# A change to a kernel

A Trainium2 kernel in raw Bass. Each change is traced through the code before it is run; then its result is given, and at the end why.

## The inputs

From the reference program:

~~~python
kernel_name = 'mk_gps_d1_gnn_r8_305a37'
~~~

The reference program's inputs, by name, type and shape:

~~~text
x: float32 [12500, 256]
src: int32 [200000]
dst: int32 [200000]
L0_gnn_weight: float32 [256, 256]
L0_gnn_attn_l: float32 [4, 64]
L0_gnn_attn_r: float32 [4, 64]
L0_mix_Wq: float32 [256, 256]
L0_mix_Wk: float32 [256, 256]
L0_mix_Wv: float32 [256, 256]
L0_mix_Wm: float32 [256, 256]
L0_mix_W1: float32 [512, 512]
L0_mix_W2: float32 [512, 256]
L0_mix_g1: float32 [256]
L0_mix_b1: float32 [256]
L0_mix_g2: float32 [256]
L0_mix_b2: float32 [256]
L0_ffn_sW1: float32 [256, 256]
L0_ffn_sb1: float32 [256]
L0_ffn_sW2: float32 [256, 128]
L0_ffn_sb2: float32 [128]
L0_ffn_sW3: float32 [128, 256]
L0_ffn_sb3: float32 [256]
L0_ffn_eW1: float32 [4, 256, 128]
L0_ffn_eb1: float32 [4, 128]
L0_ffn_eW2: float32 [4, 128, 64]
L0_ffn_eb2: float32 [4, 64]
L0_ffn_eW3: float32 [4, 64, 256]
L0_ffn_eb3: float32 [4, 256]
L0_ffn_gW: float32 [256, 4]
L0_ffn_gb: float32 [4]
~~~

## The kernel

This version passes the check below. Parts that the changes do not touch are left out, as marked.

~~~python
from contextlib import ExitStack
import concourse.bass as bass
from concourse import mybir
F32 = mybir.dt.float32
F32R = mybir.dt.float32r
I32 = mybir.dt.int32
ALU = mybir.AluOpType
ACT = mybir.ActivationFunctionType
AXX = mybir.AxisListType.X
N_NODES = 12500
C = 256
HEADS, HEAD_CH = 4, 64
MIX_HEADS, MIX_CH = 8, 32
EXPERTS, TOPK = 4, 2
LN_EPS, ATT_EPS = 1e-5, 1e-6
P = 128
R = 125
T = 4
GR = R * T
NG = N_NODES // GR
CK = C // P
BANK = 512
XT_W = C + HEADS
XA_W = XT_W + HEADS
KX_W = C + 2
W_AT, W_TOTAL = {}, 0
# ... lines 27 to 30 left out
def gps_layer(nc, A):
    ctx = ExitStack()
    with ctx:
        def sb(name, shape, dt=F32, stack=ctx):
            return stack.enter_context(nc.sbuf_tensor(name, shape, dt))
        sems = {}
        def sem(name):
            if name not in sems:
                sems[name] = ctx.enter_context(nc.semaphore("s_" + name))
            return sems[name]
        def need(eng, name, count):
            if not (isinstance(count, int) and count <= 0):
                eng.wait_ge(sem(name), count)
# ... lines 44 to 51 left out
        ident = sb("ident", [P, P])
        w_hi = sb("w_hi", [P, W_TOTAL], F32R)
        w_lo = sb("w_lo", [P, W_TOTAL], F32R)
        gate_w = sb("gate_w", [P, CK, P], F32R)
        out_bias = sb("out_bias", [P, C], F32R)
# ... lines 57 to 63 stand in the diff
        b2_bc = sb("b2_bc", [R, C])
        h_bias = sb("h_bias", [P, 4])
# ... lines 66 to 68 left out
        e2_bias = sb("e2_bias", [P, 2])
        gate_bias = sb("gate_bias", [P, 1])
# ... lines 71 to 77 stand in the diff
        mv = [sb(f"mv_{n}", [R, T, 2]) for n in "xmyzv"]
        rs = [sb(f"rs_{n}", [R, T]) for n in "xmyzv"]
        nm = [sb(f"nm_{n}", [R, T]) for n in "xmyzv"]
# ... lines 81 to 96 stand in the diff
        b1_col = sb("b1_col", [P, CK], stack=ctx1)
        gw_raw = sb("gw_raw", [P, CK, EXPERTS], stack=ctx1)
        ob_raw = sb("ob_raw", [P, C], stack=ctx1)
        ob_hi = sb("ob_hi", [P, C], F32R, stack=ctx1)
        w2_nmean = sb("w2_nmean", [P, 4], stack=ctx1)
        head_mask = sb("head_mask", [P, P], stack=ctx1)
        xn1 = [sb(f"xn1_{n}", [R, T, C], stack=ctx1) for n in range(2)]
# ... lines 104 to 109 left out
        k_lo = [sb(f"k_lo{n}", [R, T, C], F32R, stack=ctx1) for n in range(2)]
        xts = [sb(f"xts{n}", [R, T, XA_W], stack=ctx1) for n in range(2)]
        kx = sb("kx", [P, CK, KX_W], stack=ctx1)
# ... lines 113 to 128 stand in the diff
        h_lo = sb("h_lo", [P, 4, GR], F32R)
        z_hi = sb("z_hi", [P, CK, GR], F32R)
        z_lo = sb("z_lo", [P, CK, GR], F32R)
        s1_hi = sb("s1_hi", [P, 2, GR], F32R)
        s1_lo = sb("s1_lo", [P, 2, GR], F32R)
        e1_hi = sb("e1_hi", [P, 4, GR], F32R)
        e1_lo = sb("e1_lo", [P, 4, GR], F32R)
        s2_hi = sb("s2_hi", [P, GR], F32R)
# ... lines 137 to 143 stand in the diff
        soft_s = sb("soft_s", [R, 2, T])
        cmpb = sb("cmpb", [R, T, EXPERTS, 2, EXPERTS])
        rank = sb("rank", [R, T, EXPERTS])
# ... lines 147 to 153 stand in the diff
            return psum[:, b, 0:GR] if n is None else psum[:, b:b + n, 0:GR]
        def rowt(b, j, w=C):
            return psum[0:R, b + j // 2, (j % 2) * C:(j % 2) * C + w]
        def rows4(b):
            return psum[0:R, b:b + 2, :].rearrange("p b (j n) -> p (b j) n", j=2)
        def wslice(t, name, chunk, lo=0, n=None):
            at, cols = W_AT[name]
            at += chunk * cols + lo
            return t[:, at:at + (cols if n is None else n)]
        def split_mm(pe, out, w, x, first, last):
            (wh, wl), (xh, xl) = w, x
            pe.matmul(out, wh, xh, start=first, stop=False)
            pe.matmul(out, wh, xl, start=False, stop=False)
            return pe.matmul(out, wl, xh, start=False, stop=last)
        block = ctx.enter_context(nc.Block())
        def steps(eng, step, first, last):
            turns = (last - first) // 2
            with eng.Fori(first, first + 2 * turns, 2) as i:
                step(i, first % 2)
                step(i + 1, (first + 1) % 2)
            for i in range(first + 2 * turns, last):
                step(i, i % 2)
        def dma16(v, par):
            return 16 * (v // 2 + 1) if isinstance(v, int) else 8 * (v - par) + 16
        def load_idx(sp, v, par):
            sp.dma_start(idx[par][:, 0, :], src_rows[v]).then_inc(sem(f"idx{par}"), 16)
            sp.dma_start(idx[par][:, 1, :], dst_rows[v]).then_inc(sem(f"idx{par}"), 16)
        def wr(name, chunks):
            at, cols = W_AT[name]
# ... lines 183 to 211 left out
        for at in (0, 32, 64):
# ... lines 213 to 221 left out
        def _(sp):
            def load_x(v, par, prefix):
                sp.dma_start(xb[par][:], x_rows[v]).then_inc(sem(f"{prefix}{par}"), 16)
            load_x(0, 0, "x")
# ... lines 226 to 253 stand in the diff
                    load_idx(sp, i + 2, par)
                if c:
                    need(sp, "out", i - 1)
                    sp.dma_start(out_rows[i - 2], xmid[par][:]).then_inc(sem(f"st{par}"), 16)
                if a and more:
                    need(sp, "t", i + 1)
                    load_x(i + 2, par, "y")
# ... lines 261 to 268 left out
        def _(pe):
            def transposes(src, b, done):
                for c in range(CK):
                    for j in range(T):
                        last = pe.transpose(psum[:, b + c, j * R:(j + 1) * R], src[:, j, c * P:(c + 1) * P],
                                            ident[0:R, 0:R])
                last.then_inc(sem(done), 1)
# ... lines 276 to 297 left out
            def p1_kx(v, par, pair, first=False, last=False):
# ... lines 299 to 307 left out
                if pair == 1:
                    end.then_inc(sem("kx"), 1)
            def phase1(v, par, kx=True, more=True):
                p1_k(v, par)
                if more:
                    p1_transpose(v + 1, 1 - par)
                for pair in range(2):
# ... lines 315 to 320 stand in the diff
            phase1(0, 0, kx=False)
            phase1(1, 1)
            steps(pe, phase1, 2, NG - 1)
# ... lines 324 to 327 left out
            for o in range(4):
                for c in range(CK):
# ... lines 330 to 346 stand in the diff
            last.then_inc(sem("p1_pe"), 1)
            def w1_part(half, o, b, x):
                for c in range(CK):
                    k = 2 * half + c
# ... lines 351 to 362 stand in the diff
                if c:
                    need(pe, *(("s1_relu", 2 * (i - 1)), ("e1_relu", 4 * (i - 2) + 1))[pair])
                for j in (2 * pair, 2 * pair + 1):
                    for k in range(4):
# ... lines 367 to 373 stand in the diff
                    need(pe, "y", i - 1)
                    transposes(row_n, 0, "mt")
                    w1_part(0, 2, 6, xT)
# ... lines 377 to 383 left out
                        need(pe, "y", i - 1)
                    transposes(row_z, 0, "zt")
# ... lines 386 to 395 stand in the diff
                        need(pe, "h_relu", 4 * (i - 1) + 1)
                    else:
# ... lines 398 to 404 left out
                    hidden("sW1", 0, 0, 5, zT).then_inc(sem("s1_mm"), 1)
                    hidden("sW1", 0, 1, 0, zT).then_inc(sem("s1_mm"), 1)
                    need(pe, "lts", i - 1)
# ... lines 408 to 420 stand in the diff
                    for e in range(EXPERTS):
                        if e == 3:
                            need(pe, "l_read", i - 1)
                        hidden("eW1", 2 * e, 0, 1 + e, zT).then_inc(sem("e1_mm"), 1)
                if a:
                    need(pe, "q", i + 1)
                    for j in range(T):
                        for q in range(CK):
                            last = pe.matmul(psum[0:R, 6, j * MIX_HEADS:(j + 1) * MIX_HEADS], tile(qf, q, j),
                                             ksum_h[:, q, :], start=q == 0, stop=q == CK - 1)
                    last.then_inc(sem("den"), 1)
# ... lines 432 to 453 stand in the diff
                    for q in range(2):
                        need(pe, "e1_lo", 2 * (i - 2) + q + 1)
                        for m in range(2):
                            e = 2 * q + m
# ... lines 458 to 467 stand in the diff
                    for j in range(T):
                        for q in range(CK):
                            last = split_mm(pe, rowt(6, j), (tile(z_hi, q, j), tile(z_lo, q, j)),
# ... lines 471 to 478 left out
                    w1_part(0, 1, 5, xT)
                if c:
                    need(pe, "s2_lo", i - 1)
# ... lines 482 to 488 stand in the diff
                            need(pe, "e2_lo", i - 1)
                        for q in range(2):
                            last = split_mm(pe, out, (tile(h_hi, q, j), tile(h_lo, q, j)),
# ... lines 492 to 498 stand in the diff
            phase2(NG, NG % 2, a=False)
            phase2(NG + 1, (NG + 1) % 2, a=False, b=False)
        @block.scalar
        def _(act):
            def normalize(out, src, which, done):
                for j in range(T):
                    last = act.activation(out[:, j, :], src(j), ACT.Identity,
                                          bias=nm[which][:, j:j + 1], scale=rs[which][:, j:j + 1])
                last.then_inc(sem(done), 1)
# ... lines 508 to 512 left out
            def p1_copyT(v, par):
                need(act, "x1t", v + 1)
                need(act, "xt_mm", 2 * (v - 1))
                act.activation(x1T_hi[par][:], colT(0, 2), ACT.Copy).then_inc(sem("x1T_hi"), 1)
            def phase1(v, par, more=2):
                need(act, "k_mm", v + 1)
                need(act, "k_split", v)
                act.activation(kf[:], rows4(2), ACT.Exp).then_inc(sem("k_exp"), 1)
                if more >= 1:
                    p1_copyT(v + 1, 1 - par)
                for pair in range(2):
                    need(act, "xt_mm", 2 * v + pair + 1)
                    if pair == 0:
                        need(act, f"tab{par}", 2 * dma16(v - 2, par))
                    act.activation(xts[par][:, 2 * pair:2 * pair + 2, :], psum[0:R, 4:6, 0:XA_W],
                                   ACT.Copy).then_inc(sem("xts"), 1)
                if more >= 2:
                    p1_norm(v + 2, par)
# ... lines 531 to 537 left out
            for v in range(NG - 3, NG):
# ... lines 539 to 544 left out
                if v == NG - 1:
                    for c in range(CK):
                        act.activation(wslice(w_hi, "W1", 2 + c), wslice(w_raw, "W1", 2 + c), ACT.Identity,
# ... lines 548 to 555 stand in the diff
            def relu_split(out, hi, b, bias, count, mm, done):
                need(act, mm, count)
                act.activation(out, colT(b), ACT.Relu, bias=bias)
# ... lines 559 to 565 stand in the diff
                if c:
# ... lines 567 to 577 stand in the diff
                    if b:
                        relu_split(relu[0][:, o, :], h_hi[:, o, :], 4 + o, h_bias[:, o:o + 1],
                                   4 * (i - 1) + o + 1, "h_mm", "h_relu")
                    if c and o == 0:
                        need(act, "zt", i - 1)
                        act.activation(z_hi[:], colT(0, 2), ACT.Copy).then_inc(sem("z_hi"), 1)
                if b:
                    need(act, "e1_lo", 2 * (i - 2))
# ... lines 586 to 594 stand in the diff
                    need(act, "s2_lo", i - 2)
                    for o in range(2):
                        relu_split(relu[2][:, o, :], s1_hi[:, o, :], 5 if o == 0 else 0, s1_bias[:, o:o + 1],
# ... lines 598 to 601 left out
                if a:
                    need(act, "q_mm", i + 1)
                    need(act, "qz", i)
                    act.activation(qf[:], colT(6, 2), ACT.Exp).then_inc(sem("q_exp"), 1)
                if c:
                    for e in range(EXPERTS):
                        if e == 0:
                            need(act, *(("h_lo", 2 * (i - 1) + 1) if b else ("e2_lo", i - 2)))
                        if e == 2:
                            need(act, *(("h_lo", 2 * (i - 1) + 2) if b else ("e1_lo", 2 * (i - 2))))
                        relu_split(relu[e // 2][:, e % 2, :], e1_hi[:, e, :], 1 + e, e1_bias[:, e:e + 1],
                                   4 * (i - 2) + e + 1, "e1_mm", "e1_relu")
# ... lines 614 to 625 stand in the diff
                if c:
                    need(act, "s1_lo", i - 1)
                    relu_split(relu[2][:, 0, :], s2_hi[:], 4, s2_bias[:, 0:1], i - 1, "s2_mm", "s2_relu")
# ... lines 629 to 634 left out
                    act.activation(h_hi[:, 0:2, :], relu[0][:], ACT.Copy).then_inc(sem("e2_hi"), 1)
                if a:
                    need(act, "rs_m", i + 1)
# ... lines 638 to 644 stand in the diff
            phase2(NG, NG % 2, a=False)
            phase2(NG + 1, (NG + 1) % 2, a=False, b=False)
        @block.vector
        def _(dve):
            tt, ts, stt = dve.tensor_tensor, dve.tensor_scalar, dve.scalar_tensor_tensor
            def stats(which, tiles, src):
                for j in tiles:
                    dve.bn_stats(bn[which % 4][:, j, :], src(j))
            def aggregate(which, done):
                dve.drain()
                for j in range(T):
                    last = dve.bn_aggr(mv[which][:, j, :], bn[which % 4][:, j, :])
                last.then_inc(sem(done), 1)
# ... lines 658 to 677 left out
            tt(wx_lo[:], wx_raw[:], wx_hi[:], ALU.subtract).then_inc(sem("w_split1"), 1)
            p1_stats(1, 1)
            def p1_lowT(v, par):
                need(dve, "x1T_hi", v + 1)
                tt(x1T_lo[par][:], colT(0, 2), x1T_hi[par][:], ALU.subtract).then_inc(sem("x1T"), 1)
            def phase1(v, par, more=2):
                if more >= 2:
                    p1_stats(v + 2, par)
                need(dve, "kx", v - 1)
                need(dve, "xn1", v + 1)
                if isinstance(v, int) and v < 2:
                    need(dve, "xr_ones", 1)
                dve.tensor_copy(xr_hi[par][:, :, 0:C], xn1[par][:]).then_inc(sem("xr_hi"), 1)
                need(dve, "k_exp", v + 1)
                ts(kf[:], kf[:], 1.0, None, ALU.min)
                if more >= 1:
                    p1_lowT(v + 1, 1 - par)
                dve.drain()
                stt(kf[:], rows4(2), 1.0, kf[:], ALU.add, ALU.max).then_inc(sem("kf"), 1)
                dve.drain()
                dve.tensor_copy(k_hi[par][:], kf[:]).then_inc(sem("k_hi"), 1)
# ... lines 699 to 703 left out
            def small_constants():
# ... lines 705 to 710 left out
                for e in range(EXPERTS):
                    tt(gate_sel[:, e // 2, e % 2 * HEAD_CH:(e % 2 + 1) * HEAD_CH],
                       ident[:, e:e + 1].broadcast_to([P, HEAD_CH]),
                       ident[:, 32 + e:33 + e].broadcast_to([P, HEAD_CH]), ALU.add)
# ... lines 715 to 722 stand in the diff
                    dve.tensor_copy(out_bias[at:at + EXPERTS + 1, :], ob_raw[at:at + EXPERTS + 1, :])
                dve.tensor_copy(ob_hi[64:64 + EXPERTS + 1, :], ob_raw[64:64 + EXPERTS + 1, :])
                dve.reduce_sum(w2_nmean[:], w2, AXX)
                dve.drain()
                ts(w2_nmean[:], w2_nmean[:], -1.0 / C, None, ALU.mult).then_inc(sem("w2_mean"), 1)
                tt(gate_w[:, :, EXPERTS:2 * EXPERTS], gw_raw[:], gate_w[:, :, 0:EXPERTS], ALU.subtract)
                tt(out_bias[64:64 + EXPERTS + 1, :], ob_raw[64:64 + EXPERTS + 1, :], ob_hi[64:64 + EXPERTS + 1, :],
                   ALU.subtract)
# ... lines 731 to 737 stand in the diff
                            wslice(w_hi, "W2", k), ALU.add, ALU.subtract)
                if n == 2:
# ... lines 740 to 746 stand in the diff
                else:
# ... lines 748 to 753 stand in the diff
            per = MIX_HEADS // CK
            for q in range(CK):
# ... lines 756 to 762 stand in the diff
            tt(g_lo[:], psum[:, 5, :].rearrange("p (q n) -> p q n", q=CK), g_hi[:],
               ALU.subtract).then_inc(sem("g_split"), 1)
            dve.nop().then_inc(sem("p1_dve"), 1)
            def soft_chain_in(i, par, a, c):
# ... lines 767 to 774 left out
                if c:
                    tt(soft[:, 0, :, :], lt[:, :, 0:EXPERTS], soft[:, 0, :, :], ALU.add).then_inc(sem("l_read"), 1)
# ... lines 777 to 782 left out
                tt(s, s, m.unsqueeze(3).broadcast_to(s.shape), ALU.subtract).then_inc(sem("soft_sub"), 1)
            def soft_views(a, c):
                lo, hi = (0 if c else 1), (2 if a else 1)
# ... lines 786 to 807 left out
                dve.reduce_sum(rank[:], cmpb[:].rearrange("p t e n j -> p t e (n j)"), AXX)
# ... lines 809 to 815 stand in the diff
                dve.drain()
                dve.reciprocal(top_s[:], top_s[:])
                dve.drain()
                tt(top_e[:], top_e[:], top_s[:].unsqueeze(2).broadcast_to([R, T, EXPERTS]), ALU.mult)
                dve.drain()
# ... lines 821 to 828 stand in the diff
                dve.drain()
                dve.reciprocal(rden[:], rden[:])
# ... lines 831 to 843 stand in the diff
                for h in range(HEADS):
                    for j in range(T):
# ... lines 846 to 849 left out
                        else:
                            last = stt(gnn[:, j, :], part, al, gnn[:, j, :], ALU.mult, ALU.add)
# ... lines 852 to 858 stand in the diff
                if b:
                    graph_layer(i - 1, 1 - par)
# ... lines 861 to 869 stand in the diff
                if c:
                    compare(i)
                if a:
# ... lines 873 to 875 left out
                    stt(qf[:], colT(6, 2), 1.0, qf[:], ALU.add, ALU.max).then_inc(sem("q"), 1)
# ... lines 877 to 886 left out
                if a:
                    need(dve, "dx", i + 1)
                    tt(qf[:], qf[:], colT(6, 2), ALU.mult).then_inc(sem("q_den"), 1)
# ... lines 890 to 893 left out
                if a:
                    need(dve, "qz_hi", i + 1)
                    tt(z_lo[:], qf[:], z_hi[:], ALU.subtract).then_inc(sem("qz"), 1)
                if c:
                    need(dve, "e2_relu", 2 * (i - 1))
                    need(dve, "gb", i - 1)
                    tt(relu[0][:], relu[0][:], colT(4, 2), ALU.mult).then_inc(sem("e2g"), 1)
                if b:
                    need(dve, "rs_y", i)
                    need(dve, f"st{1 - par}", dma16(i - 3, 1 - par))
                    for j in range(T):
# ... lines 905 to 919 stand in the diff
                    tt(xmid[1 - par][:], xmid[1 - par][:], base[:], ALU.add).then_inc(sem("xmid"), 1)
# ... lines 921 to 929 left out
                if c:
                    need(dve, "out_mm", i - 1)
                    tt(xmid[par][:], xmid[par][:], rows4(2), ALU.add).then_inc(sem("out"), 1)
# ... lines 933 to 939 stand in the diff
            phase2(NG - 1, (NG - 1) % 2, more=False)
            phase2(NG, NG % 2, a=False)
            phase2(NG + 1, (NG + 1) % 2, a=False, b=False)
        @block.gpsimd
        def _(pool):
            ptt, pts = pool.tensor_tensor, pool.tensor_scalar
            def rstd(which, mvs, count, done, plus_one=None):
# ... lines 947 to 954 left out
                ptt(nm[which][:], nmean[which][:], rs[which][:], ALU.mult).then_inc(sem(done), 1)
# ... lines 956 to 959 left out
            pool.affine_select(out=ident[:], in_=ident[:], compare_op=ALU.not_equal, fill=1.0, base=0,
                               pattern=[[-1, P]], channel_multiplier=1).then_inc(sem("ident"), 1)
# ... lines 962 to 965 left out
            pool.memset(out_bias[:].bitcast(F32), 0.0).then_inc(sem("zeroed"), 1)
# ... lines 967 to 974 left out
            def phase1(v, par, more=True):
                if more:
                    p1_rstd(v + 2, par)
                need(pool, "xr_hi", v + 1)
                need(pool, "kx", v - 1)
                ptt(xr_lo[par][:, :, 0:C], xn1[par][:], xr_hi[par][:, :, 0:C], ALU.subtract).then_inc(sem("x_split"), 1)
                need(pool, "k_hi", v + 1)
                ptt(k_lo[par][:], kf[:], k_hi[par][:], ALU.subtract).then_inc(sem("k_split"), 1)
# ... lines 983 to 1007 stand in the diff
                        idx[par][:, 1, j:j + 1], 0)).then_inc(sem("gath"), 16)
                    pool.indirect_dma_start(ag[par][:, j, :], None, table_al.ap(), bass.IndirectOffsetOnAxis(
                        idx[par][:, 0, j:j + 1], 0)).then_inc(sem("gath"), 16)
            def low(out, src, hi, done):
                ptt(out, src, hi, ALU.subtract).then_inc(sem(done), 1)
            def phase2(i, par, a=True, b=True, c=True, more=True):
                if a:
                    gathers(par)
                if b:
                    for n in range(2):
                        need(pool, "h_relu", 4 * (i - 1) + 2 * n + 2)
                        low(h_lo[:, 2 * n:2 * n + 2, :], relu[n][:], h_hi[:, 2 * n:2 * n + 2, :], "h_lo")
                if c:
                    need(pool, "s1_relu", 2 * (i - 1))
                    low(s1_lo[:], relu[2][:], s1_hi[:], "s1_lo")
                if b:
                    need(pool, "t", i)
                    need(pool, "gnn", i)
                    bv = base[:].rearrange("p j (h d) -> p j h d", h=HEADS)
                    ptt(bv, bv, gnn[:].unsqueeze(2).broadcast_to([R, T, HEADS, HEAD_CH]),
                        ALU.add).then_inc(sem("base"), 1)
                if c:
                    for n in range(2):
                        need(pool, "e1_relu", 4 * (i - 2) + 2 * n + 2)
                        low(e1_lo[:, 2 * n:2 * n + 2, :], relu[n][:], e1_hi[:, 2 * n:2 * n + 2, :], "e1_lo")
                if a and more:
                    rs_of_x(i + 1, 1 - par)
                if b:
                    need(pool, "y", i - 1)
                    rstd(LY, "mv_y", i, "rs_y")
                if c:
                    need(pool, "s2_relu", i - 1)
                    low(s2_lo[:], relu[2][:, 0, :], s2_hi[:], "s2_lo")
                if a:
                    need(pool, "m_norm", i)
                    rstd(LM, "mv_m", i + 1, "rs_m")
                if b:
# ... lines 1045 to 1051 stand in the diff
            steps(pool, phase2, 3, NG - 1)
            phase2(NG - 1, (NG - 1) % 2, more=False)
# ... lines 1054 to 1073 left out
~~~

## The check

Each version is built for the chip and then run in the instruction-level simulator with its race detector on. The run must end, and the outputs must be finite and agree with the reference within bounds. A version can fail by a data race, a semaphore race, a deadlock, NaN or inf, wrong values, a read of memory that it has not written, or a refusal by the build. The simulator fills memory that was never written with NaN and refuses most reads of bytes that still belong to an earlier tile. The race detector takes semaphore waits and drains, with what follows from them, as order. Queue order serves between TensorE's matmuls and transposes, except in the row-tile case below; on another engine it does not order a compute instruction's write after an earlier compute instruction's read, whatever the distance. It also counts as data races, when nothing orders them, two engines on one PSUM bank and 32-partition quadrant, reads included; two matmuls from different row tiles of one tiling mode into one bank and quadrant; and two Pool instructions in which different Q7 cores both read or both write the same 16 partitions, the cores being counted from each operand's start partition. A wait on an engine's compute instruction covers its earlier compute instructions. Most reads of SBUF or PSUM bytes last written under another tensor's name are refused, padding included.

## Change 1, to the kernel above

~~~diff
--- before.py
+++ after.py
@@ -57,7 +57,6 @@
         gate_sel = sb("gate_sel", [P, 2, P], F32R)
         ksum_h = sb("ksum_h", [P, CK, MIX_HEADS])
         den_sel = sb("den_sel", [P, CK, P], F32R)
-        den_rows = sb("den_rows", [R, T, P])
         g_hi = sb("g_hi", [P, CK, C], F32R)
         g_lo = sb("g_lo", [P, CK, C], F32R)
         g2_bc = sb("g2_bc", [R, C])
@@ -71,7 +70,7 @@
         beats = sb("beats", [R, EXPERTS, 2, EXPERTS])
         neg_half = sb("neg_half", [R, T])
         eps = sb("eps", [R, T])
-        gate_rows = sb("gate_rows", [R, T, P])
+        scale_rows = sb("scale_rows", [R, T, P])
         rs1 = [sb(f"rs1_{n}", [R, T]) for n in range(2)]
         xb = [sb(f"xb{n}", [R, T, C]) for n in range(2)]
         bn = [sb(f"bn_{n}", [R, T, 6]) for n in "xmyz"]
@@ -81,16 +80,22 @@
         veps = [sb(f"veps_{n}", [R, T]) for n in "xmyzv"]
         nmean = [sb(f"nmean_{n}", [R, T]) for n in "xmyzv"]
         LX, LM, LY, LZ = (0, 4), 1, 2, 3
+        ctx0 = ExitStack()
+        wk_raw = sb("wk_raw", [P, CK, C], stack=ctx0)
+        wx_raw = sb("wx_raw", [P, CK, XA_W], stack=ctx0)
+        attn_bc = sb("attn_bc", [P, 2, C], stack=ctx0)
+        attn_prod = sb("attn_prod", [P, 2, CK, C], stack=ctx0)
+        ctx0.close()
+        row_n = sb("row_n", [R, T, C])
+        xT_hi = sb("xT_hi", [P, CK, GR], F32R)
+        xT_lo = sb("xT_lo", [P, CK, GR], F32R)
+        idx = [sb(f"idx{n}", [R, 2, T], I32) for n in range(2)]
         ctx1 = ExitStack()
         w_raw = sb("w_raw", [P, W_TOTAL], stack=ctx1)
-        wk_raw = sb("wk_raw", [P, CK, C], stack=ctx1)
         wk_hi = sb("wk_hi", [P, CK, C], F32R, stack=ctx1)
         wk_lo = sb("wk_lo", [P, CK, C], F32R, stack=ctx1)
-        wx_raw = sb("wx_raw", [P, CK, XA_W], stack=ctx1)
         wx_hi = sb("wx_hi", [P, CK, XA_W], F32R, stack=ctx1)
         wx_lo = sb("wx_lo", [P, CK, XA_W], F32R, stack=ctx1)
-        attn_bc = sb("attn_bc", [P, 2, C], stack=ctx1)
-        attn_prod = sb("attn_prod", [P, 2, CK, C], stack=ctx1)
         wv = sb("wv", [P, CK, C], stack=ctx1)
         wm = sb("wm", [P, CK, C], stack=ctx1)
         g1_col = sb("g1_col", [P, CK], stack=ctx1)
@@ -113,16 +118,13 @@
         kxT = sb("kxT", [P, CK, C], stack=ctx1)
         kvT = sb("kvT", [P, CK, P], stack=ctx1)
         ctx1.close()
-        row_n = sb("row_n", [R, T, C])
         row_z = sb("row_z", [R, T, C])
         base = sb("base", [R, T, C])
         xmid = [sb(f"xmid{n}", [R, T, C]) for n in range(2)]
-        xT_hi = sb("xT_hi", [P, CK, GR], F32R)
-        xT_lo = sb("xT_lo", [P, CK, GR], F32R)
         qf = sb("qf", [P, CK, GR])
         rden = sb("rden", [R, T, MIX_HEADS])
         rden_hi = sb("rden_hi", [R, T, MIX_HEADS], F32R)
-        rdenT = sb("rdenT", [P, GR], F32R)
+        scaleT = sb("scaleT", [P, GR], F32R)
         mT_hi = sb("mT_hi", [P, CK, GR], F32R)
         mT_lo = sb("mT_lo", [P, CK, GR], F32R)
         h_hi = sb("h_hi", [P, 4, GR], F32R)
@@ -137,7 +139,6 @@
         s2_lo = sb("s2_lo", [P, GR], F32R)
         relu = [sb(f"relu{n}", [P, 2, GR]) for n in range(3)]
         logits = sb("logits", [P, GR])
-        idx = [sb(f"idx{n}", [R, 2, T], I32) for n in range(2)]
         xg = [sb(f"xg{n}", [R, T, XT_W]) for n in range(2)]
         ag = [sb(f"ag{n}", [R, T, HEADS]) for n in range(2)]
         soft = sb("soft", [R, 2, T, 4])
@@ -147,7 +148,6 @@
         top_e = sb("top_e", [R, T, EXPERTS])
         top_s = sb("top_s", [R, T])
         top_hi = sb("top_hi", [R, T, EXPERTS], F32R)
-        gateT = sb("gateT", [P, GR], F32R)
         gnn = sb("gnn", [R, T, HEAD_CH])
         psum = ctx.enter_context(nc.psum_tensor("psum", [P, 8, BANK], F32))
         def colT(b, n=None):
@@ -226,28 +226,29 @@
             for to, of in first_loads:
                 sp.dma_start(to, of).then_inc(sem("w_first"), 16)
             load_x(1, 1, "x")
+            need(sp, "xn1", 1)
+            load_x(2, 0, "x")
             need(sp, "zeroed", 1)
             for to, of in later_loads:
                 sp.dma_start(to, of, allow_slow_non_contiguous=True).then_inc(sem("w_later"), 16)
-            def phase1(v, par, more=True):
-                if more:
-                    need(sp, "xn1", v + 1)
-                    load_x(v + 2, par, "x")
+            def phase1(v, par):
+                if not isinstance(v, int) or v + 3 < NG:
+                    need(sp, "xn1", v + 2)
+                    load_x(v + 3, 1 - par, "x")
+                elif v + 2 < NG:
+                    need(sp, "xn1", v + 2)
+                    load_x((v + 3) % 2, (v + 3) % 2, "y")
+                    load_idx(sp, (v + 3) % 2, (v + 3) % 2)
                 need(sp, "xts", 2 * (v + 1))
                 sp.dma_start(xt_rows[v], xts[par][:, :, 0:XT_W]).then_inc(sem(f"tab{par}"), 16)
                 sp.dma_start(al_rows[v], xts[par][:, :, XT_W:XA_W]).then_inc(sem(f"tab{par}"), 16)
-            steps(sp, phase1, 0, NG - 3)
-            for v in range(NG - 3, NG):
-                phase1(v, v % 2, more=v + 2 < NG)
-            need(sp, "xn1", NG)
-            load_x(0, 0, "y")
-            load_x(1, 1, "y")
+            steps(sp, phase1, 0, NG - 5)
+            for v in range(NG - 5, NG):
+                phase1(v, v % 2)
             need(sp, "tab0", 32 * ((NG + 1) // 2))
             need(sp, "tab1", 32 * (NG // 2))
             sp.nop().then_inc(sem("tables"), 1)
             enter_phase2(sp)
-            load_idx(sp, 0, 0)
-            load_idx(sp, 1, 1)
             def phase2(i, par, a=True, c=True, more=True):
                 if a and more:
                     need(sp, "gath", 128 * (i + 1))
@@ -315,6 +316,20 @@
                     p1_table(v, par, pair)
                     if kx:
                         p1_kx(v - 1, 1 - par, pair, first=isinstance(v, int) and v == 1)
+            def hidden(name, chunk, o, b, x, n=CK):
+                for c in range(n):
+                    last = split_mm(pe, colT(b), (wslice(w_hi, name, chunk + c, o * P, P),
+                                                  wslice(w_lo, name, chunk + c, o * P, P)),
+                                    (x[0][:, c, :], x[1][:, c, :]), c == 0, c == n - 1)
+                return last
+            def p2_transpose_x(i):
+                need(pe, "x_norm", i + 1)
+                transposes(row_n, 2, "xt2")
+            def p2_q(i):
+                need(pe, "xT", i + 1)
+                for q in range(CK):
+                    last = hidden("Wq", 0, q, 6 + q, (xT_hi, xT_lo))
+                last.then_inc(sem("q_mm"), 1)
             need(pe, "ident", 1)
             p1_transpose(0, 0)
             need(pe, "w_split1", 1)
@@ -330,17 +345,21 @@
                     last = pe.matmul(psum[:, 0, o:o + 1], wslice(w_raw, "W1", 2 + c, o * P, P), b1_col[:, c:c + 1],
                                      start=c == 0, stop=c == CK - 1)
             last.then_inc(sem("hb_mm"), 1)
+            p2_transpose_x(0)
             need(pe, "kxs", 1)
+            need(pe, "xts", 2 * NG)
             for c in range(CK):
                 for q in range(CK):
-                    last = pe.transpose(psum[:, 2 + c, q * P:(q + 1) * P], kx[:, q, c * P:(c + 1) * P], ident[:])
+                    last = pe.transpose(psum[:, 4 + c, q * P:(q + 1) * P], kx[:, q, c * P:(c + 1) * P], ident[:])
             last.then_inc(sem("kxt_mm"), 1)
             need(pe, "kxT", 1)
             for q in range(CK):
                 for c in range(CK):
-                    last = pe.matmul(psum[:, 4, q * P:(q + 1) * P], wv[:, c, q * P:(q + 1) * P],
+                    last = pe.matmul(psum[:, 1, q * P:(q + 1) * P], wv[:, c, q * P:(q + 1) * P],
                                      kxT[:, c, q * P:(q + 1) * P], start=c == 0, stop=c == CK - 1)
             last.then_inc(sem("kv_mm"), 1)
+            need(pe, "w_lo", 2)
+            p2_q(0)
             need(pe, "kvT", 1)
             for q in range(CK):
                 last = pe.matmul(psum[:, 5, q * C:(q + 1) * C], kvT[:, q, :], wm[:, q, :], start=True, stop=True)
@@ -351,12 +370,6 @@
                     last = split_mm(pe, colT(b), (wslice(w_hi, "W1", k, o * P, P), wslice(w_lo, "W1", k, o * P, P)),
                                     (x[0][:, c, :], x[1][:, c, :]), k == 0, k == 3)
                 return last
-            def hidden(name, chunk, o, b, x, n=CK):
-                for c in range(n):
-                    last = split_mm(pe, colT(b), (wslice(w_hi, name, chunk + c, o * P, P),
-                                                  wslice(w_lo, name, chunk + c, o * P, P)),
-                                    (x[0][:, c, :], x[1][:, c, :]), c == 0, c == n - 1)
-                return last
             def w2_pair(i, pair, c):
                 if pair == 0:
                     need(pe, "h_lo", 2 * i)
@@ -367,7 +380,7 @@
                         last = split_mm(pe, rowt(0, j), (tile(h_hi, k, j), tile(h_lo, k, j)),
                                         (wslice(w_hi, "W2", k), wslice(w_lo, "W2", k)), k == 0, k == 3)
                 last.then_inc(sem("w2"), 1)
-            def phase2(i, par, a=True, b=True, c=True):
+            def phase2(i, par, a=True, b=True, c=True, started=False):
                 xT, mT, zT = (xT_hi, xT_lo), (mT_hi, mT_lo), (z_hi, z_lo)
                 if b:
                     need(pe, "m_norm", i)
@@ -386,10 +399,9 @@
                 if b:
                     for o in range(2, 4):
                         w1_part(1, o, 4 + o, mT).then_inc(sem("h_mm"), 1)
-                if a:
-                    need(pe, "x_norm", i + 1)
+                if a and not started:
                     need(pe, "out", i - 2)
-                    transposes(row_n, 2, "xt2")
+                    p2_transpose_x(i)
                 if c:
                     need(pe, "zT", i - 1)
                     if b:
@@ -408,13 +420,10 @@
                     for j in range(T):
                         last = pe.transpose(psum[0:R, 4, j * P:(j + 1) * P], logits[:, j * R:(j + 1) * R], ident[:])
                     last.then_inc(sem("ltt"), 1)
-                if a:
-                    need(pe, "xT", i + 1)
+                if a and not started:
                     if b:
                         need(pe, "h_relu", 4 * (i - 1) + 4)
-                    for q in range(CK):
-                        last = hidden("Wq", 0, q, 6 + q, xT)
-                    last.then_inc(sem("q_mm"), 1)
+                    p2_q(i)
                 if c:
                     if not a:
                         need(pe, "out", i - 2)
@@ -432,22 +441,22 @@
                 for pair in range(2):
                     if b:
                         w2_pair(i, pair, c)
-                    if a and pair == 0:
-                        need(pe, "den_rows", i + 1)
+                    if pair == 0:
+                        if c:
+                            need(pe, "gate_rows", i - 1)
+                        if a:
+                            need(pe, "den_rows", i + 1)
+                        elif b:
+                            need(pe, "h_relu", 4 * (i - 1) + 4)
                         for j in range(T):
-                            last = pe.transpose(psum[:, 7, j * R:(j + 1) * R], den_rows[:, j, :], ident[0:R, 0:R])
-                        last.then_inc(sem("dt"), 1)
+                            last = pe.transpose(psum[:, 7, j * R:(j + 1) * R], scale_rows[:, j, :], ident[0:R, 0:R])
+                        last.then_inc(sem("scale_t"), 1)
                     if a and pair == 1:
-                        need(pe, "rdenT", i + 1)
+                        need(pe, "scaleT", i + 1)
                         for q in range(CK):
-                            last = pe.matmul(colT(6 + q), den_sel[:, q, :], rdenT[:], start=True, stop=True)
+                            last = pe.matmul(colT(6 + q), den_sel[:, q, :], scaleT[:], start=True, stop=True)
                         last.then_inc(sem("dx"), 1)
                 if c:
-                    need(pe, "gate_rows", i - 1)
-                    need(pe, "s1_relu", 2 * (i - 1))
-                    for j in range(T):
-                        last = pe.transpose(psum[:, 5, j * R:(j + 1) * R], gate_rows[:, j, :], ident[0:R, 0:R])
-                    last.then_inc(sem("gt"), 1)
                     need(pe, "s1_lo", i - 1)
                     need(pe, "e1_relu", 4 * (i - 1))
                     hidden("sW2", 0, 0, 4, (s1_hi, s1_lo)).then_inc(sem("s2_mm"), 1)
@@ -458,10 +467,10 @@
                             last = split_mm(pe, colT(2 + q), (wslice(w_hi, "eW2", e), wslice(w_lo, "eW2", e)),
                                             (e1_hi[:, e, :], e1_lo[:, e, :]), m == 0, m == 1)
                         last.then_inc(sem("e2_mm"), 1)
-                    need(pe, "gateT", i - 1)
+                    need(pe, "scaleT", i + 1)
                     need(pe, "s2_relu", i - 1)
                     for q in range(2):
-                        last = pe.matmul(colT(4 + q), gate_sel[:, q, :], gateT[:], start=True, stop=True)
+                        last = pe.matmul(colT(4 + q), gate_sel[:, q, :], scaleT[:], start=True, stop=True)
                     last.then_inc(sem("gb"), 1)
                 if a:
                     need(pe, "qz", i + 1)
@@ -482,7 +491,7 @@
                     need(pe, "e2_relu", 2 * (i - 1))
                     for j in range(T):
                         out = rowt(2, j)
-                        pe.matmul(out, gateT[:, j * R:(j + 1) * R], out_bias[:], start=True, stop=False)
+                        pe.matmul(out, scaleT[:, j * R:(j + 1) * R], out_bias[:], start=True, stop=False)
                         split_mm(pe, out, (s2_hi[:, j * R:(j + 1) * R], s2_lo[:, j * R:(j + 1) * R]),
                                  (wslice(w_hi, "sW3", 0), wslice(w_lo, "sW3", 0)), False, False)
                         if j == 0:
@@ -492,7 +501,7 @@
                                             (wslice(w_hi, "eW3", q), wslice(w_lo, "eW3", q)), False, q == 1)
                     last.then_inc(sem("out_mm"), 1)
             need(pe, "g_split", 1)
-            phase2(0, 0, b=False, c=False)
+            phase2(0, 0, b=False, c=False, started=True)
             phase2(1, 1, c=False)
             phase2(2, 0)
             steps(pe, phase2, 3, NG)
@@ -548,8 +557,16 @@
                                        scale=g1_col[:, c:c + 1])
                 lo, hi = plain_parts[v - (NG - 3)]
                 act.activation(w_hi[:, lo:hi], w_raw[:, lo:hi], ACT.Copy).then_inc(sem("w_hi"), 1)
+            def p2_norm_x(i, par):
+                need(act, "rs_x", i + 1)
+                normalize(row_n, lambda j: xb[par][:, j, :], LX[par], "x_norm")
+            def p2_copy_xT(i):
+                need(act, "xt2", i + 1)
+                act.activation(xT_hi[:], colT(2, 2), ACT.Copy).then_inc(sem("xT_hi"), 1)
+            p2_norm_x(0, 0)
+            p2_copy_xT(0)
             need(act, "kxt_mm", 1)
-            act.activation(kxT[:], psum[:, 2:4, 0:C], ACT.Copy).then_inc(sem("kxT"), 1)
+            act.activation(kxT[:], psum[:, 4:6, 0:C], ACT.Copy).then_inc(sem("kxT"), 1)
             need(act, "p1_pe", 1)
             act.activation(g_hi[:], psum[:, 5, :].rearrange("p (q n) -> p q n", q=CK), ACT.Copy).then_inc(sem("g_hi"), 1)
             act.nop().then_inc(sem("p1_act"), 1)
@@ -559,7 +576,7 @@
                 act.activation(hi, colT(b), ACT.Relu, bias=bias).then_inc(sem(done), 1)
             def soft_part(a, c):
                 return soft[:, 0 if c else 1:2 if a else 1, :, :]
-            def phase2(i, par, a=True, b=True, c=True):
+            def phase2(i, par, a=True, b=True, c=True, started=False):
                 if b:
                     need(act, "mt", i)
                     act.activation(mT_hi[:], colT(0, 2), ACT.Copy).then_inc(sem("mT_hi"), 1)
@@ -567,11 +584,10 @@
                     need(act, "rs_z", i - 1)
                     need(act, "zt", i - 2)
                     normalize(row_z, lambda j: xmid[par][:, j, :], LZ, "z_norm")
-                if a:
-                    need(act, "rs_x", i + 1)
+                if a and not started:
                     if b:
                         need(act, "mt", i)
-                    normalize(row_n, lambda j: xb[par][:, j, :], LX[par], "x_norm")
+                    p2_norm_x(i, par)
                 if b:
                     need(act, "e2_lo", i - 2)
                 for o in range(2):
@@ -586,9 +602,8 @@
                     for o in range(2, 4):
                         relu_split(relu[1][:, o - 2, :], h_hi[:, o, :], 4 + o, h_bias[:, o:o + 1],
                                    4 * (i - 1) + o + 1, "h_mm", "h_relu")
-                if a:
-                    need(act, "xt2", i + 1)
-                    act.activation(xT_hi[:], colT(2, 2), ACT.Copy).then_inc(sem("xT_hi"), 1)
+                if a and not started:
+                    p2_copy_xT(i)
                 if c:
                     need(act, "lt", i - 1)
                     act.activation(logits[:], colT(4), ACT.Identity, bias=gate_bias[:, 0:1]).then_inc(sem("lts"), 1)
@@ -614,12 +629,8 @@
                         if e == 1:
                             need(act, "gates", i - 1)
                             act.activation(top_e[:], soft[:, 0, :, :], ACT.Exp).then_inc(sem("top_exp"), 1)
-                if a:
-                    need(act, "dt", i + 1)
-                    act.activation(rdenT[:], colT(7), ACT.Copy).then_inc(sem("rdenT"), 1)
-                if c:
-                    need(act, "gt", i - 1)
-                    act.activation(gateT[:], colT(5), ACT.Copy).then_inc(sem("gateT"), 1)
+                need(act, "scale_t", i + 1)
+                act.activation(scaleT[:], colT(7), ACT.Copy).then_inc(sem("scaleT"), 1)
                 if a:
                     need(act, "q_den", i + 1)
                     act.activation(z_hi[:], qf[:], ACT.Copy).then_inc(sem("qz_hi"), 1)
@@ -638,7 +649,7 @@
                     need(act, "xt2", i + 1)
                     normalize(row_n, lambda j: rowt(6, j), LM, "m_norm")
             enter_phase2(act)
-            phase2(0, 0, b=False, c=False)
+            phase2(0, 0, b=False, c=False, started=True)
             phase2(1, 1, c=False)
             phase2(2, 0)
             steps(act, phase2, 3, NG)
@@ -715,8 +726,8 @@
                 per = MIX_HEADS // CK
                 for h in range(MIX_HEADS):
                     tt(den_sel[:, h // per, h % per * MIX_CH:(h % per + 1) * MIX_CH],
-                       ident[:, h:h + 1].broadcast_to([P, MIX_CH]),
-                       ident[:, 32 + h:33 + h].broadcast_to([P, MIX_CH]), ALU.add)
+                       ident[:, 8 + h:9 + h].broadcast_to([P, MIX_CH]),
+                       ident[:, 40 + h:41 + h].broadcast_to([P, MIX_CH]), ALU.add)
                 need(dve, "zeroed", 1)
                 dve.tensor_copy(gate_w[:, :, 0:EXPERTS], gw_raw[:])
                 for at in (0, 32):
@@ -731,7 +742,7 @@
             def second_parts(n):
                 need(dve, "w_hi", n + 1)
                 lo, hi = plain_parts[n]
-                tt(w_lo[:, lo:hi], w_raw[:, lo:hi], w_hi[:, lo:hi], ALU.subtract)
+                tt(w_lo[:, lo:hi], w_raw[:, lo:hi], w_hi[:, lo:hi], ALU.subtract).then_inc(sem("w_lo"), 1)
                 if n == 1:
                     for k in range(4):
                         stt(wslice(w_lo, "W2", k), wslice(w_raw, "W2", k), w2_nmean[:, k:k + 1],
@@ -740,7 +751,18 @@
                     for c in range(CK):
                         stt(wslice(w_lo, "W1", 2 + c), wslice(w_raw, "W1", 2 + c), g1_col[:, c:c + 1],
                             wslice(w_hi, "W1", 2 + c), ALU.mult, ALU.subtract)
+            def x_stats(v, par):
+                need(dve, f"y{par}", dma16(v, par))
+                need(dve, "rs_x", v - 1)
+                stats(LX[par], range(T), lambda j: xb[par][:, j, :])
+                aggregate(LX[par], "mv_x")
+            def p2_lowT(i):
+                need(dve, "xT_hi", i + 1)
+                tt(xT_lo[:], colT(2, 2), xT_hi[:], ALU.subtract).then_inc(sem("xT"), 1)
             for v in range(NG - 3, NG):
+                if v == NG - 1:
+                    need(dve, "rs_x1", NG)
+                    x_stats(0, 0)
                 phase1(v, v % 2, more=NG - 1 - v)
                 if v == NG - 3:
                     small_constants()
@@ -748,6 +770,7 @@
                     second_parts(v - (NG - 3) - 1)
             need(dve, "kx", NG)
             dve.tensor_copy(kx[:], psum[:, 6:8, 0:KX_W]).then_inc(sem("kxs"), 1)
+            p2_lowT(0)
             need(dve, "hb_mm", 1)
             dve.tensor_copy(h_bias[:], psum[:, 0, 0:4])
             dve.drain()
@@ -756,7 +779,7 @@
                 ts(ksum_h[:, q, q * per:(q + 1) * per], head_mask[:, 0:P:MIX_CH], kx[:, q, C:C + 1], None, ALU.mult)
             need(dve, "kv_mm", 1)
             for q in range(CK):
-                last = tt(kvT[:, q, :], psum[:, 4, q * P:(q + 1) * P], head_mask[:], ALU.mult)
+                last = tt(kvT[:, q, :], psum[:, 1, q * P:(q + 1) * P], head_mask[:], ALU.mult)
             last.then_inc(sem("kvT"), 1)
             second_parts(2)
             need(dve, "g_hi", 1)
@@ -809,7 +832,7 @@
             def top_weights(i):
                 dve.drain()
                 need(dve, "top_exp", i - 1)
-                need(dve, "gt", i - 2)
+                need(dve, "scale_t", i)
                 stt(top_e[:], rank[:], float(TOPK), top_e[:], ALU.is_lt, ALU.mult)
                 dve.drain()
                 dve.reduce_sum(top_s[:], top_e[:], AXX)
@@ -821,8 +844,8 @@
                 dve.tensor_copy(top_hi[:], top_e[:])
                 dve.drain()
                 for at in (0, 64):
-                    dve.tensor_copy(gate_rows[:, :, at:at + EXPERTS], top_hi[:])
-                tt(gate_rows[:, :, 32:32 + EXPERTS], top_e[:], top_hi[:], ALU.subtract).then_inc(sem("gate_rows"), 1)
+                    dve.tensor_copy(scale_rows[:, :, at:at + EXPERTS], top_hi[:])
+                tt(scale_rows[:, :, 32:32 + EXPERTS], top_e[:], top_hi[:], ALU.subtract).then_inc(sem("gate_rows"), 1)
             def one_over_den(i):
                 need(dve, "den", i + 1)
                 ts(rden[:], psum[0:R, 6, 0:T * MIX_HEADS].rearrange("p (j h) -> p j h", j=T), ATT_EPS, None, ALU.add)
@@ -831,13 +854,8 @@
                 dve.drain()
                 dve.tensor_copy(rden_hi[:], rden[:])
                 dve.drain()
-                dve.tensor_copy(den_rows[:, :, 0:MIX_HEADS], rden_hi[:])
-                tt(den_rows[:, :, 32:32 + MIX_HEADS], rden[:], rden_hi[:], ALU.subtract).then_inc(sem("den_rows"), 1)
-            def x_stats(v, par):
-                need(dve, f"y{par}", dma16(v, par))
-                need(dve, "rs_x", v - 1)
-                stats(LX[par], range(T), lambda j: xb[par][:, j, :])
-                aggregate(LX[par], "mv_x")
+                dve.tensor_copy(scale_rows[:, :, 8:8 + MIX_HEADS], rden_hi[:])
+                tt(scale_rows[:, :, 40:40 + MIX_HEADS], rden[:], rden_hi[:], ALU.subtract).then_inc(sem("den_rows"), 1)
             def graph_layer(v, par):
                 dve.drain()
                 need(dve, "base", v)
@@ -852,7 +870,7 @@
                     if h == HEADS - 1:
                         last.then_inc(sem("gnn"), 1)
                     dve.drain()
-            def phase2(i, par, a=True, b=True, c=True, more=True):
+            def phase2(i, par, a=True, b=True, c=True, more=True, started=False):
                 if b:
                     need(dve, "mT_hi", i)
                     tt(mT_lo[:], colT(0, 2), mT_hi[:], ALU.subtract).then_inc(sem("mT"), 1)
@@ -861,9 +879,8 @@
                 if c:
                     need(dve, "z_hi", i - 1)
                     tt(z_lo[:], colT(0, 2), z_hi[:], ALU.subtract).then_inc(sem("zT"), 1)
-                if a:
-                    need(dve, "xT_hi", i + 1)
-                    tt(xT_lo[:], colT(2, 2), xT_hi[:], ALU.subtract).then_inc(sem("xT"), 1)
+                if a and not started:
+                    p2_lowT(i)
                 if a or c:
                     soft_chain_in(i, par, a, c)
                     soft_chain_out(i, a, c)
@@ -905,15 +922,15 @@
                         last = stt(xmid[1 - par][:, j, :], rowt(0, j), rs[LY][:, j:j + 1], g2_bc[:],
                                    ALU.mult, ALU.mult)
                     last.then_inc(sem("y"), 1)
+                if c:
+                    need(dve, "e2_hi", i - 1)
+                    tt(h_lo[:, 0:2, :], relu[0][:], h_hi[:, 0:2, :], ALU.subtract).then_inc(sem("e2_lo"), 1)
                 if a:
                     need(dve, "rs_m", i)
                     for pair in range(2):
                         need(dve, "m_mm", 2 * i + pair + 1)
                         stats(LM, (2 * pair, 2 * pair + 1), lambda j: rowt(6, j))
                     aggregate(LM, "mv_m")
-                if c:
-                    need(dve, "e2_hi", i - 1)
-                    tt(h_lo[:, 0:2, :], relu[0][:], h_hi[:, 0:2, :], ALU.subtract).then_inc(sem("e2_lo"), 1)
                 if b:
                     dve.drain()
                     need(dve, "base", i)
@@ -933,7 +950,7 @@
             enter_phase2(dve)
             need(dve, "masks", 1)
             x_stats(0, 0)
-            phase2(0, 0, b=False, c=False)
+            phase2(0, 0, b=False, c=False, started=True)
             phase2(1, 1, c=False)
             phase2(2, 0)
             steps(dve, phase2, 3, NG - 1)
@@ -983,25 +1000,27 @@
             p1_rstd(1, 1)
             phase1(0, 0)
             pool.memset(beats[:], 1.0)
-            pool.memset(gate_rows[:], 0.0)
-            pool.memset(den_rows[:], 0.0)
+            pool.memset(scale_rows[:], 0.0)
             pool.drain()
             for at in (0, 64):
-                pool.memset(gate_rows[:, :, at + EXPERTS:at + EXPERTS + 1], 1.0)
+                pool.memset(scale_rows[:, :, at + EXPERTS:at + EXPERTS + 1], 1.0)
             for n, sign in ((0, 1), (1, -1)):
                 last = pool.affine_select(out=beats[:, :, n, :], in_=beats[:, :, n, :], compare_op=ALU.is_gt, fill=0.0,
                                           base=0, pattern=[[sign, EXPERTS], [-sign, EXPERTS]], channel_multiplier=0)
             last.then_inc(sem("masks"), 1)
             phase1(1, 1)
             steps(pool, phase1, 2, NG - 3)
-            for v in range(NG - 3, NG):
-                phase1(v, v % 2, more=v + 2 < NG)
-            pool.nop().then_inc(sem("p1_pool"), 1)
             def rs_of_x(v, par):
                 need(pool, f"idx{par}", 2 * dma16(v, par))
                 need(pool, "t", v - 1)
                 need(pool, "gnn", v - 1)
                 rstd(LX[par], "mv_x", v + 1, "rs_x", plus_one=rs1[par])
+            for v in range(NG - 3, NG):
+                if v == NG - 1:
+                    need(pool, "xn1", NG)
+                    rs_of_x(0, 0)
+                phase1(v, v % 2, more=v + 2 < NG)
+            pool.nop().then_inc(sem("p1_pool"), 1)
             def gathers(par):
                 for j in range(T):
                     pool.indirect_dma_start(xg[par][:, j, :], None, table_xt.ap(), bass.IndirectOffsetOnAxis(
@@ -1045,7 +1064,6 @@
                     need(pool, "z_norm", i - 1)
                     rstd(LZ, "mv_z", i, "rs_z")
             enter_phase2(pool)
-            rs_of_x(0, 0)
             phase2(0, 0, b=False, c=False)
             phase2(1, 1, c=False)
             phase2(2, 0)
~~~

### Trace

1. Hunks in order.
 - Tensors: `den_rows` and `gate_rows` merge into `scale_rows`. `rdenT` and `gateT` merge into `scaleT`. `wk_raw`, `wx_raw`, `attn_bc` and `attn_prod` move to a new `ctx0`, closed before `row_n`, `xT_hi`, `xT_lo` and `idx` are allocated.
 - SP: x loads run one tile earlier. The loads of y tiles 0 and 1 and `load_idx` move into `phase1` under an `elif`.
 - PE: `hidden`, `p2_transpose_x` and `p2_q` move up and run for tile 0 in the phase 1 tail. kxT goes to banks 4-5, kv to bank 1. One transpose into bank 7 serves both scales (`scale_t`).
 - ACT: `p2_norm_x(0, 0)` and `p2_copy_xT(0)` go early. One `scaleT` copy remains.
 - DVE: `den_sel` uses rows 8 and 40. There is a new `w_lo` semaphore. `x_stats(0, 0)` is added at v = NG-1, `p2_lowT(0)` comes after `kxs`, and `e2_lo` goes before the m statistics.
 - Pool: one memset covers `scale_rows`. `rs_of_x(0, 0)` moves to v = NG-1.

2. `ctx0` overlay, in bytes per partition. Old tensors: `wk_raw` 2048, `wx_raw` 2·264·4 = 2112, `attn_bc` 2048, `attn_prod` 4096, total 10304. New tensors: `row_n` 4096, `xT_hi` 4000, `xT_lo` 4000, total 12096, then `idx`. With stack placement `idx` begins past the old tensors, so the early index loads touch none of them. `row_n` and xT are fully written by ACT and DVE before PE reads them. The overlay closes for names. The weight splits that read the old tensors are phase 1 setup, partly left out.

3. `scale_rows` columns. Gates occupy 0-3, 32-35 and 64-67, with ones at 4 and 68. Denominators occupy 8-15 and 40-47. The sets are disjoint. `den_sel` picks identity rows 8+h and 40+h; `gate_sel` picks e and 32+e. The other rows have zero selectors. `out_bias` is memset to zero outside its own rows, so the denominator rows contribute finite values times zero there. The column merge is consistent.

4. SP phase 1: which loads are issued? NG = 12500/500 = 25. Before the loop: x tile 0, x tile 1, then `need(sp, "xn1", 1)` and x tile 2. In the loop, v = 0 waits for xn1 >= 2 and loads tile 3 into xb1, which tile 1 has left. A middle trip, v = 10, waits for xn1 >= 12 and loads tile 13 into xb1. The steps run v = 0..19, that is `steps(sp, phase1, 0, NG - 5)`. Parity and the wait both agree with `need(sp, "xn1", v + 2)`.

5. Last trips, as Python integers 20..24.
 - v = 20: 23 < 25, loads x tile 23 into xb1.
 - v = 21: 24 < 25, loads x tile 24 into xb0.
 - v = 22: 25 < 25 is false. The `elif v + 2 < NG` gives 24 < 25, true. It waits for xn1 >= 24, then `load_x((v + 3) % 2, (v + 3) % 2, "y")` with 25 % 2 = 1, so y tile 1 and `load_idx(sp, 1, 1)`.
 - v = 23: 26 < 25 is false, and 25 < 25 is false too. No load.
 - v = 24: 27 < 25 and 26 < 25 are both false. No load.
 The trip that would have given 26 % 2 = 0 is v = 23, and its condition excludes it.

6. Does anything else load y tile 0? The old `load_x(0, 0, "y")` and `load_idx(sp, 0, 0)` are removed. The opening `load_x(0, 0, "x")` uses prefix x, so it increments x0. SP's phase 2 loads `i + 2`, the first for parity 0 being tile 2, behind `need(sp, "t", i + 1)`, after `enter_phase2(sp)`. Nothing increments y0 or idx0 before phase 2.

7. Who waits for y0? In the DVE loop at v = 24 = NG-1, after `need(dve, "rs_x1", NG)`, `x_stats(0, 0)` runs `need(dve, f"y{par}", dma16(v, par))`. `dma16(0, 0)` = 16·(0//2 + 1) = 16, positive and so a real wait. y0 stays 0, and DVE stops before `phase1(24)`.
 Pool stops too: at v = 24 `rs_of_x(0, 0)` needs idx0 >= 2·16 = 32, with idx0 at 0.

8. Can another engine release them? DVE never issues `xr_hi` or `kf` for tile 24, so the kx product of tile 24 lacks its operands and `need(dve, "kx", NG)` could not pass later either. Pool never reaches its `p1_pool` nop. ACT waits in `p2_norm_x(0, 0)` at `need(act, "rs_x", i + 1)`, rs_x >= 1, which Pool would give only after idx0. PE waits for x_norm >= 1 in `p2_transpose_x(0)`. SP could produce y0 only in phase 2, through tile 2's load, which needs t >= 1, produced by phase 2 work on tile 0. The chain closes on itself.

9. A second place: the DVE tail still runs `x_stats(0, 0)` after `need(dve, "masks", 1)`, in addition to the new one. That would bring mv_x to 2 with tile 0 only. Pool's `rs_of_x(1, 1)`, waiting for mv_x >= 2, could then read `mv[4]` with nothing ordering it after the write by `x_stats(1, 1)`. This is a race on `mv[4]`, but it lies past the stopped wait of step 7.

10. Tail banks. xt2 uses banks 2-3, where tile 24's k was read by `stt(kf[:], rows4(2)...)`. kxT moves to 4-5 behind `need(pe, "xts", 2 * NG)`, which covers ACT's last read of 4-5. kv in bank 1 and Wq in 6-7 follow `kxs` and `kxT`; the DVE read of banks 6-7 ends with `kxs`. `p2_q(0)` waits for `w_lo` >= 2, which `second_parts(0)` and `second_parts(1)` would supply, the latter only after DVE's `phase1(24)`. None of this is reached.

11. Could something fail earlier? Up to v = 22 the new work is SP's earlier x loads, each behind the xn1 count for the slot's previous tile (step 4), plus y tile 1 and idx1 behind xn1 >= 24. The merged memset on Pool is followed by `pool.drain()` before the ones. No earlier fault shows in the printed lines.

12. Ranking. The missing load of y tile 0 and its indices is certain on every schedule and is met in phase 1's last trip. The repeated `x_stats(0, 0)` would be a race later, but is never reached. Forecast: DVE waits for y0 and Pool for idx0 for ever, so the run deadlocks.

Verdict before the run: it deadlocks (chance of passing: 2 in 100).

### Result

The version deadlocked.

~~~text
DeadlockException: Deadlock detected!
simulate(): machine quiescent with 16 timeline(s) still parked — deadlock:
  core 0 I-173: parked on SemWait { wait: SyncWait { sync_type: semaphore, id: 112, ant_name: Some("s_p1_pe"), wait_mode: sem_ge_imm, wait_value: Some(1), wait_reg: None }, receive_overhead_ns: 0 }
  core 0 I-2493: parked on SemWait { wait: SyncWait { sync_type: semaphore, id: 189, ant_name: Some("s_rs_x"), wait_mode: sem_ge_imm, wait_value: Some(1), wait_reg: None }, receive_overhead_ns: 8 }
  core 0 I-3197: parked on SemWait { wait: SyncWait { sync_type: semaphore, id: 119, ant_name: Some("s_y0"), wait_mode: sem_ge_imm, wait_value: Some(16), wait_reg: None }, receive_overhead_ns: 7 }
[cut]
~~~

## Trying a fix

Steps 5 to 7 found this: I-3197 is DVE's wait for y0 >= 16, I-2493 ACT's for rs_x >= 1, I-173 one for p1_pe >= 1. SP trip 23 must issue tile 0's loads. The repeated `x_stats(0, 0)` of step 9 must go too.

~~~diff
--- before.py
+++ after.py
@@ -236,5 +236,5 @@
                     need(sp, "xn1", v + 2)
                     load_x(v + 3, 1 - par, "x")
-                elif v + 2 < NG:
+                elif v + 1 < NG:
                     need(sp, "xn1", v + 2)
                     load_x((v + 3) % 2, (v + 3) % 2, "y")
@@ -950,5 +950,4 @@
             enter_phase2(dve)
             need(dve, "masks", 1)
-            x_stats(0, 0)
             phase2(0, 0, b=False, c=False, started=True)
             phase2(1, 1, c=False)
~~~

Trip 22 still loads tile 1; trip 23 waits for xn1 >= 25 and loads y tile 0 and idx0, giving 16 and 32. Trip 24 loads nothing. With one `x_stats(0, 0)`, mv_x again counts one per tile. The new wait needs only the normalization of tile 24, already produced in ACT's trip 22. The risk is the early tail and merged scales, never reached before, whose order partly rests on left-out lines. Chance of passing: 80 in 100.

The patched version passed the check.

The run confirms that the patched version ends with right values in the simulator; it was not run on a chip. The patch cures the fault: trip 23 supplies y tile 0 and its indices, and nothing that the change set out to do is given up. Dropping the tail's `x_stats(0, 0)` mends the second place. No run tested either hunk alone, so that race is not proven.

## Why change 1 failed

The rule comes from the code: a wait needs enough increments that do not themselves depend on that wait having passed. Before the change, `load_x(0, 0, "y")` and `load_idx(sp, 0, 0)` stood after the loop and under no condition, so no guard could skip them. A chip would hang too; the Trainium skill's page "Debugging Trainium Hangs" lists unsatisfiable semaphore waits as a cause.

The trace in hindsight. The forecast was right. Step 5 decided it by running v = 20 to 24, and steps 6 and 7 tied it to the wait for y0 that the message prints.

Step 8 is false in "PE waits for x_norm >= 1 in `p2_transpose_x(0)`". Tile 24's kx product must precede that call, since only printed lines without it lie between there and `need(pe, "kxs", 1)`. PE therefore likely parks in that product, for operands of tile 24; those lines are left out.

Step 9's second fault, mv_x reaching 2 on tile 0 alone, was never run; it rests on `rstd`'s left-out wait. The patched version lacks it, having dropped the tail's `x_stats(0, 0)`. Its pass also settles the overlay, merged rows and tail banks of steps 2, 3 and 10 for the simulator.

To carry over. When explicit prefetches are folded into the last trips of a peeled loop, evaluate the guard for each of those trips and check that every removed load is still issued exactly once, at a point that its issuing engine can reach without the wait that needs the load having passed. When a consumer is moved earlier, check that its old call is gone, since a second increment satisfies a later count.
